# A change to a kernel

A Trainium2 kernel in raw Bass. Each change is traced through the code before it is run; then its result is given, and at the end why.

## The kernel

This version passes the check below. Parts that the changes do not touch are left out, as marked.

~~~python
import math
from contextlib import ExitStack
import concourse.bass as bass
from concourse import mybir
F32 = mybir.dt.float32
BF16 = mybir.dt.bfloat16
I32 = mybir.dt.int32
U32 = mybir.dt.uint32
U16 = mybir.dt.uint16
F32R = mybir.dt.float32r
ALU = mybir.AluOpType
ACT = mybir.ActivationFunctionType
AX = mybir.AxisListType
P = 125
D = 256
KC = D // 128
HEADS = 8
DH = D // HEADS
EPS = 1e-5
FAR = -1.0e30
ds = bass.ds
class Kit:
    def __init__(self, nc, ctx, stage):
        self.nc, self.ctx, self.stage, self.sems, self.unraised = nc, ctx, stage, [], []
        ctx.callback(self.clear)
    def start(self):
        engines = (self.nc.sync, self.nc.scalar, self.nc.vector, self.nc.tensor, self.nc.gpsimd)
        for i, sem in enumerate(self.sems):
            if not any(sem is s for s in self.unraised):
                engines[i % len(engines)].sem_inc(sem, 1)
        self.nc.all_engine_barrier()
        return self.ctx.enter_context(self.nc.Block())
    def clear(self):
        if self.sems:
            self.nc.clear_and_free_semaphores(self.sems)
            self.nc.all_engine_barrier()
    def sb(self, name, shape, dt=F32):
        return self.ctx.enter_context(self.nc.sbuf_tensor(f"{self.stage}_{name}", shape, dt))
    def share(self, *groups):
        sizes = [sum(shape if name is None else 4 * math.prod(shape[1:]) for name, shape in group) for group in groups]
        made = []
        for group, size in zip(groups, sizes):
            whole = [*group, (None, max(sizes) - size)]
            with ExitStack() as part:
                ctx = part if group is not groups[-1] else self.ctx
                took = [ctx.enter_context(self.nc.sbuf_tensor(f"{self.stage}_{name or f'gap{len(made)}_{i}'}", shape if name else [128, shape // 4], F32))
                        for i, (name, shape) in enumerate(whole) if name or shape]
                made.append([t for t, (name, _) in zip(took, [x for x in whole if x[0] or x[1]]) if name])
        return made
    def ps(self, name, shape, dt=F32):
        return self.ctx.enter_context(self.nc.psum_tensor(f"{self.stage}_{name}", shape, dt))
    def sem(self, name):
        self.sems.append(self.nc.alloc_semaphore(f"{self.stage}_{name}"))
        return self.sems[-1]
    def gather_sem(self, name):
        self.unraised.append(self.sem(name))
        return self.sems[-1]
def seen(count):
    return count + 1
class Chain:
    def __init__(self, eng, sem):
        self.eng, self.sem, self.base, self.n = eng, sem, 0, 0
    def at(self, base):
        self.base, self.n = base, 0
    def step(self, ins):
        ins.then_inc(self.sem, 1)
        self.n += 1
    def after(self):
        self.eng.wait_ge(self.sem, seen(self.base + self.n))
    def link(self, ins):
        self.step(ins)
        self.after()
def rsqrt_eps(dve, chain, out, var, tmp):
    v, t = tmp
    chain.link(dve.tensor_scalar(v, var, EPS, None, ALU.add))
    chain.link(dve.tensor_scalar(t.bitcast(I32), v.bitcast(I32), 1, None, ALU.arith_shift_right))
    chain.link(dve.tensor_scalar(out.bitcast(I32), t.bitcast(I32), -1.0, float(0x5F3759DF), ALU.mult, ALU.add))
    for _ in range(3):
        chain.link(dve.tensor_tensor(t, out, out, ALU.mult))
        chain.link(dve.tensor_tensor(t, t, v, ALU.mult))
        chain.link(dve.tensor_scalar(t, t, -0.5, 1.5, ALU.mult, ALU.add))
        if _ < 2:
            chain.link(dve.tensor_tensor(out, out, t, ALU.mult))
    chain.link(dve.tensor_tensor(out, out, t, ALU.mult))
RSQRT_STEPS = 15
AGGREGATE_STEPS = 6
def aggregate_stats(dve, chain, mean, var, stats, size):
    even, odd, dev_even, dev_odd = stats[:, :, 1], stats[:, :, 4], stats[:, :, 2], stats[:, :, 5]
    chain.step(dve.tensor_tensor(mean, even, odd, ALU.add))
    chain.step(dve.tensor_tensor(var, even, odd, ALU.subtract))
    chain.link(dve.tensor_tensor(dev_even, dev_even, dev_odd, ALU.add))
    chain.step(dve.tensor_scalar(mean, mean, 0.5, None, ALU.mult))
    chain.link(dve.scalar_tensor_tensor(out=var, in0=var, scalar=0.25, in1=var, op0=ALU.mult, op1=ALU.mult))
    chain.link(dve.scalar_tensor_tensor(out=var, in0=dev_even, scalar=1.0 / size, in1=var, op0=ALU.mult, op1=ALU.add))
def wait_apart(eng, sem, value, passed):
    eng.wait_ge(sem, value)
    eng.sem_inc(passed, 1)
def split_high(dve, high, whole):
    return dve.tensor_copy(high.bitcast(F32R), whole)
def split_rest(dve, rest, whole, high):
    return dve.tensor_tensor(rest.bitcast(F32R), whole, high, ALU.subtract)
def product_of_parts(pe, out, lhs, rhs, start, stop):
    order = ((0, 0), (0, 1), (1, 0))
    for i, (a, b) in enumerate(order):
        last = pe.matmul(out, lhs[a].bitcast(F32R), rhs[b].bitcast(F32R), start=start and i == 0, stop=stop and i == len(order) - 1)
    return last
HALVES = (slice(0, 112), slice(112, P))
def in_halves(eng, out, in_, sem):
    for part in HALVES:
        eng.dma_start(out[part], in_[part]).then_inc(sem, 16)
# ... lines 111 to 241 stand in the diff
        self.b = k % 2
        count = lambda k: layer * (n_groups // 2 + (k % 2 == 0) * (n_groups % 2)) + (k // 2) + j
        self.m = count(k)
def pipeline(eng, layer, n_groups, steps):
    depth = max(lag for lag, _ in steps)
    def turn(k, j):
        for lag, f in steps:
            g = k - lag
            if isinstance(j, int) and not 0 <= g < n_groups:
                continue
            f(Group(g + 2 * j, j, g, layer, n_groups))
    pairs = (n_groups - depth) // 2
    for k in range(depth):
        turn(k, 0)
    with eng.Fori(0, pairs, 1) as j:
        turn(depth, j)
        turn(depth + 1, j)
    for k in range(depth + 2 * pairs, n_groups + depth):
        turn(k, 0)
def mix(nc, io, dram, keep, NT):
    N = io["x"].shape[0]
    L, _, FF = io["L0_mix_W1"].shape
    NG = NT // 2
    T2 = 2 * P
    FC = FF // 128
    SCALE = float(DH) ** -0.25
    uses = (NG // 2 + NG % 2, NG // 2)
# ... lines 269 to 275 stand in the diff
            [("w1_high", [128, KC, FF]), ("w1_rest", [128, KC, FF]), ("w2_high", [128, FC, D]), ("w2_rest", [128, FC, D]),
             ("uT_high", [128, 2, FC, T2]), (None, at_w1), ("uT_rest", [128, 2, FC, T2]), (None, 4 * (4 * KC * FF // 2 - 2 * FC * T2)),
             ("hT_rest", [128, 2, KC, T2])])
        kT_all = big[:].rearrange("p t d -> p (t d)")[:, 0:KC * N].rearrange("p (k n) -> p k n", k=KC)
        extra = big[0:P]
        wq, wk, wv, wo = (k.sb(n, [128, KC, D]) for n in ("wq", "wk", "wv", "wo"))
# ... lines 282 to 288 stand in the diff
        xhat = k.sb("xhat", [P, 2, 2, D])
        hT = k.sb("hT", [128, 2, KC, T2])
        kexp = k.sb("kexp", [128, 2, KC, T2])
        kt = k.sb("kt", [P, 2, 2, D])
        vt = k.sb("vt", [P, 2, 2, D])
        kmaxs, ksums = k.sb("kmaxs", [128, KC, NG]), k.sb("ksums", [128, KC, NG])
# ... lines 295 to 309 left out
        ps = [k.ps(f"ps{i}", [128, 512]) for i in range(8)]
        def tok(bank):
            return bank[0:P, :].rearrange("p (t d) -> p t d", t=2)
        def feat(bank):
            return bank[:, 0:KC * T2].rearrange("p (k n) -> p k n", k=KC)
# ... lines 315 to 321 stand in the diff
        xhat_ready, xT_in_psum, hT_ready, h_stored = pair("xhat_ready"), pair("xT_in_psum"), pair("hT_ready"), pair("h_stored")
        k_in_psum, kmax_taken, k_copied = pair("k_in_psum"), pair("kmax_taken"), pair("k_copied")
        kbias_ready = k.sem("kbias_ready")
# ... lines 325 to 331 left out
        down_in_psum, down_taken = pair("down_in_psum"), pair("down_taken")
        bias_added = k.sem("bias_added")
        w_high_done, w_split = k.sem("w_high_done"), k.sem("w_split")
# ... lines 335 to 354 stand in the diff
                for i, name in enumerate(("ln1_g", "ln1_b")):
                    sp.dma_start(ln[:, i, :], io[f"L0_mix_{name}"][ds(l, 1)].rearrange("l (k p) -> p (l k)", p=128),
                                 allow_slow_non_contiguous=True).then_inc(wa_loaded, 16)
                sp.dma_start(bo[:], io["L0_mix_bo"][ds(l, 1)][None].broadcast_to([128, 1, D])).then_inc(wa_loaded, 16)
            def load_feed(l):
                for i, name in enumerate(("ln2_g", "ln2_b")):
                    sp.dma_start(ln[:, 2 + i, :], io[f"L0_mix_{name}"][ds(l, 1)].rearrange("l (k p) -> p (l k)", p=128),
                                 allow_slow_non_contiguous=True).then_inc(wb_loaded, 16)
                sp.dma_start(w1[:], io["L0_mix_W1"][ds(l, 1)].rearrange("l (k p) n -> p (l k) n", p=128)).then_inc(wb_loaded, 16)
                sp.dma_start(w2[:], io["L0_mix_W2"][ds(l, 1)].rearrange("l (k p) n -> p (l k) n", p=128)).then_inc(wb_loaded, 16)
                sp.dma_start(b2[:], io["L0_mix_b2"][ds(l, 1)][None].broadcast_to([P, 1, D])).then_inc(wb_loaded, 16)
                sp.dma_start(b1[:], io["L0_mix_b1"][ds(l, 1)].rearrange("l (k p) -> p (l k)", p=128),
                             allow_slow_non_contiguous=True).then_inc(wb_loaded, 16)
            def layer(l):
                wait_apart(sp, res2_done, seen(l * (NG * 2)), passed_sp)
                load_feed(l)
                def store_h(g):
                    wait_apart(sp, hT_ready[g.b], seen(g.m + 1), passed_sp)
                    sp.dma_start(dram["hT"][ds(g.i, 1)].rearrange("g p k n -> p (g k) n"), hT[:, g.b]).then_inc(h_stored[g.b], 16)
# ... lines 374 to 376 left out
                def load_h(g):
                    wait_apart(sp, v_in_psum[g.b], seen(g.m), passed_sp)
                    wait_apart(sp, q_in_psum[g.b], seen(l * uses[g.b]), passed_sp)
                    sp.dma_start(hL[:, g.b], dram["hT"][ds(g.i, 1)].rearrange("g p k n -> p (g k) n")).then_inc(h_loaded[g.b], 16)
                pipeline(sp, l, NG, [(0, load_h)])
                def load_h2(g):
                    wait_apart(sp, q_in_psum[g.b], seen(g.m), passed_sp)
                    wait_apart(sp, v_in_psum[g.b], seen((l + 1) * uses[g.b]), passed_sp)
                    sp.dma_start(hL[:, g.b], dram["hT"][ds(g.i, 1)].rearrange("g p k n -> p (g k) n")).then_inc(h_loaded2[g.b], 16)
# ... lines 386 to 400 left out
            in_halves(sp, dram["mix_out"].rearrange("(t p) d -> p t d", p=P), X, mix_stored)
            sp.wait_ge(mix_stored, seen(32))
        @block.gpsimd
        def _(pool):
# ... lines 405 to 407 left out
            pool.affine_select(out=same_head[:], in_=same_head[:], compare_op=ALU.is_ge, fill=0.0,
                               base=0, pattern=[[-DH, 4], [0, DH]], channel_multiplier=1).then_inc(const_ready, 1)
            pool.wait_ge(const_ready, seen(3))
# ... lines 411 to 417 stand in the diff
                if r:
                    pool.wait_ge(gathered[b], r * (16 * GC))
                    pool.wait_ge(got_stored[b], r * 16)
                    pool.wait_ge(got_a_ready, seen(f - GB + 1))
                for c in range(GC):
                    e = f * GC + c
                    pool.indirect_dma_start(got[:, b, c, :], None, dram["node_rows"],
                                            bass.IndirectOffsetOnAxis(ap=ie[:, e:e + 1], axis=0)).then_inc(gathered[b], 16)
            def store(f):
# ... lines 427 to 430 left out
                pool.dma_start(edge_rows[:, f * GC:(f + 1) * GC, :], got[:, b]).then_inc(got_stored[b], 16)
# ... lines 432 to 451 left out
        def layer_norm_stats(dve, chain, g):
            for t in range(2):
# ... lines 454 to 466 stand in the diff
                chain.at(dve.snap(l * per_layer))
                dve.wait_ge(res2_done, seen(l * (2 * NG)))
                aggregate_stats(dve, chain, mean[:, :, 0], var[:], stats, D)
                rsqrt_eps(dve, chain, rstd[:, :, 0], var[:], (rtmp[:, 0, :], rtmp[:, 1, :]))
                def norm(ready, done):
                    def f(g):
                        dve.wait_ge(done[g.b], seen(g.m))
                        for t in range(2):
                            last = dve.tensor_scalar(xhat[:, g.b, t:t + 1, :], X[:, ds(2 * g.i + t, 1), :], mean[:, ds(2 * g.i + t, 1), 0],
                                                     rstd[:, ds(2 * g.i + t, 1), 0], ALU.subtract, ALU.mult)
                        last.then_inc(ready[g.b], 1)
                    return f
                def key_max(g):
                    dve.wait_ge(k_copied[g.b], seen(g.m + 1))
                    dve.tensor_reduce(kmaxs[:, :, ds(g.i, 1)], kT_all[:, :, ds(g.i * T2, T2)], AX.X, ALU.max).then_inc(kmax_taken[g.b], 1)
# ... lines 482 to 488 left out
                def take_k(g):
                    dve.wait_ge(kx_in_psum[g.b], seen(g.m + 1))
                    dve.wait_ge(ctx_done[g.b], seen(g.m))
                    dve.tensor_copy(kt[:, g.b], tok(ps[g.b])).then_inc(k_ready[g.b], 1)
# ... lines 493 to 508 left out
                dve.tensor_tensor(wm[:], wm[:], bo[:].broadcast_to([128, KC, D]), ALU.add).then_inc(wm_ready, 1)
                def per_head(ap):
                    return ap.rearrange("p t (h e) -> p (t h) e", e=DH)
                def largest(g):
                    dve.wait_ge(q_in_psum[g.b], seen(g.m + 1))
                    dve.tensor_reduce(qmax[:], per_head(tok(ps[g.b])), AX.X, ALU.max).then_inc(q_max_taken[g.b], 1)
                def shift(g):
                    dve.wait_ge(q_max_taken[g.b], seen(g.m + 1))
                    dve.wait_ge(q_exped[g.b], seen(g.m))
                    dve.tensor_tensor(per_head(qs[:, g.b]), per_head(tok(ps[g.b])), qmax[:, :, None].broadcast_to([P, 2 * HEADS, DH]),
                                      ALU.subtract).then_inc(q_shifted[g.b], 1)
                def total(g):
                    dve.wait_ge(q_exped[g.b], seen(g.m + 1))
                    dve.tensor_reduce(qsum[:], per_head(qe[:, g.b]), AX.X, ALU.add).then_inc(q_summed[g.b], 1)
# ... lines 523 to 525 left out
                def normalise(g):
                    dve.wait_ge(q_inverted[g.b], seen(g.m + 1))
                    dve.tensor_tensor(per_head(qe[:, g.b]), per_head(qe[:, g.b]), qrec[:, :, None].broadcast_to([P, 2 * HEADS, DH]),
                                      ALU.mult).then_inc(q_ready[g.b], 1)
                def residual(banks, ready, taken, bias, sem):
                    def f(g):
                        c = Chain(dve, sem)
# ... lines 533 to 535 left out
                        dve.tensor_tensor(rows, tok(ps[banks + g.b]), rows, ALU.add).then_inc(taken[g.b], 1)
                        if bias is None:
                            wait_apart(dve, taken[g.b], seen(g.m + 1), passed_dve)
                        else:
                            dve.wait_ge(taken[g.b], seen(g.m + 1))
                            dve.tensor_tensor(rows, rows, bias[:].broadcast_to([P, 2, D]), ALU.add).then_inc(bias_added, 1)
                            wait_apart(dve, bias_added, seen(l * NG + g.i + 1), passed_dve)
# ... lines 543 to 545 left out
                dve.wait_ge(res1_done, seen((l + 1) * (2 * NG)))
# ... lines 547 to 562 left out
                def split_u(g):
# ... lines 564 to 567 left out
                    def rest(f):
                        dve.wait_ge(u_high_done[f], seen(n + 1))
                        pair_f = slice(2 * f, 2 * f + 2)
# ... lines 571 to 573 left out
                    for f in range(1, FC // 2):
                        high(f)
# ... lines 576 to 582 stand in the diff
        def _(pe):
            ident = keep["ident"]
            pe.wait_ge(const_ready, seen(4))
            with pe.Fori(0, L, 1) as l:
# ... lines 587 to 589 left out
                def to_features(bank, src):
                    for kc in range(KC):
                        for t in range(2):
                            last = pe.transpose(feat(bank)[:, kc, t * P:(t + 1) * P], src[:, t, kc * 128:(kc + 1) * 128], ident[0:P, 0:P])
# ... lines 594 to 600 left out
                for f in range(FC // 2):
                    pe.wait_ge(gelu_done[f], seen(l * NG))
                pe.wait_ge(wa_loaded, seen((l + 1) * (16 * 7)))
                def x_transposes(g):
                    pe.wait_ge(xhat_ready[g.b], seen(g.m + 1))
                    pe.wait_ge(hT_ready[g.b], seen(g.m))
                    to_features(ps[g.b], xhat[:, g.b]).then_inc(xT_in_psum[g.b], 1)
# ... lines 608 to 620 left out
                def kv(g):
# ... lines 622 to 629 left out
                    by_node(ps[2 + g.b], hL[:, g.b], wv).then_inc(v_in_psum[g.b], 1)
# ... lines 631 to 646 left out
                def q_transposes(g):
                    pe.wait_ge(q_ready[g.b], seen(g.m + 1))
                    pe.wait_ge(qT_ready[g.b], seen(g.m))
                    to_features(ps[2 + g.b], qe[:, g.b]).then_inc(qT_in_psum[g.b], 1)
                def queries(g):
                    pe.wait_ge(h_loaded2[g.b], seen((g.m + 1) * 16))
                    pe.wait_ge(q_shifted[g.b], seen(g.m))
                    by_node(ps[g.b], hL[:, g.b], wq).then_inc(q_in_psum[g.b], 1)
                def attend(g):
# ... lines 656 to 658 left out
                    by_node(ps[6 + g.b], qT[:, g.b], wm).then_inc(attn_in_psum[g.b], 1)
# ... lines 660 to 664 left out
                def x1_transposes(g):
                    pe.wait_ge(xhat2_ready[g.b], seen(g.m + 1))
                    pe.wait_ge(h2T_ready[g.b], seen(g.m))
                    to_features(ps[g.b], xhat[:, g.b]).then_inc(x1T_in_psum[g.b], 1)
# ... lines 669 to 693 left out
        def _(act):
            with act.Fori(0, L, 1) as l:
# ... lines 696 to 699 left out
                for f in range(FC // 2):
                    act.wait_ge(up_in_psum[f], seen(l * NG))
                all_of(down_in_psum, l)
                def take_hT(which, in_psum, done, ready):
                    def f(g):
                        act.wait_ge(in_psum[g.b], seen(g.m + 1))
                        done(g)
                        for kc in range(KC):
                            last = act.activation(hT[:, g.b, kc, :], feat(ps[g.b])[:, kc, :], ACT.Identity,
                                                  bias=ln[:, which + 1, kc:kc + 1], scale=ln[:, which, kc:kc + 1])
# ... lines 710 to 714 left out
                def copy_k(g):
                    act.wait_ge(k_in_psum[g.b], seen(g.m + 1))
                    act.activation(kT_all[:, :, ds(g.i * T2, T2)], feat(ps[2 + g.b]), ACT.Copy).then_inc(k_copied[g.b], 1)
# ... lines 718 to 728 left out
                def take_v(g):
                    act.wait_ge(v_in_psum[g.b], seen(g.m + 1))
                    act.wait_ge(ctx_done[g.b], seen(g.m))
                    act.activation(vt[:, g.b], tok(ps[2 + g.b]), ACT.Copy).then_inc(v_ready[g.b], 1)
# ... lines 733 to 735 left out
                def take_qT(g):
                    act.wait_ge(qT_in_psum[g.b], seen(g.m + 1))
                    act.wait_ge(attn_in_psum[g.b], seen(g.m))
                    act.activation(qT[:, g.b], feat(ps[2 + g.b]), ACT.Copy).then_inc(qT_ready[g.b], 1)
                def exp_q(g):
                    act.wait_ge(q_shifted[g.b], seen(g.m + 1))
                    act.wait_ge(qT_in_psum[g.b], seen(g.m))
                    act.activation(qe[:, g.b], qs[:, g.b], ACT.Exp, scale=SCALE).then_inc(q_exped[g.b], 1)
# ... lines 744 to 760 left out
def segments(nc, io, dram, keep, NT, plan_steps):
    N = io["x"].shape[0]
    E = io["src"].shape[0]
# ... lines 764 to 766 left out
    SP_ = 110
    SC = plan_steps // SP_
    with ExitStack() as ctx:
# ... lines 770 to 795 left out
        step = k.sb("step", [SP_, SC])
# ... lines 797 to 865 left out
        def _(dve):
# ... lines 867 to 931 left out
            a_node = keep["a_node"]
# ... lines 933 to 945 left out
def aggregate(nc, io, dram, keep, NT, plan_steps):
    W = D + HEADS
    R = 4
    with ExitStack() as ctx:
# ... lines 950 to 968 left out
        ident_ready, dst_loaded, rows_loaded = k.sem("ident_ready"), ring("dst_loaded"), ring("rows_loaded")
# ... lines 970 to 979 left out
        def in_turns(eng, parts):
# ... lines 981 to 983 left out
            def turns(i, j, n):
# ... lines 985 to 988 left out
                for b in range(n):
                    for (lag, f, field), to in zip(parts, regs):
                        step = i + b - lag
# ... lines 992 to 1023 left out
            dve.tensor_tensor(z_own[:], keep["a_node"][:, :, 0:HEADS], keep["a_node"][:, :, HEADS:], ALU.add).then_inc(z_own_done, 1)
# ... lines 1025 to 1029 left out
            dve.tensor_copy(ident_bf[:], keep["ident"][:]).then_inc(ident_ready, 1)
# ... lines 1031 to 1061 left out
            def transposes(r, b):
                pe.wait_ge(sel_bf_ready[b], seen(r + 1))
                pe.wait_ge(*before(selT_ready, r, b, 2))
                for c in range(4):
                    last = pe.transpose(ps_selT[b % 2][:, c, :], sel_bf[:, b, c, :], ident_bf[:])
                last.then_inc(selT_in_psum[b], 1)
# ... lines 1068 to 1102 left out
def combine_and_route(nc, io, dram, keep, NT, CAP, SLOTS):
    N = io["x"].shape[0]
# ... lines 1105 to 1108 left out
    with ExitStack() as ctx:
# ... lines 1110 to 1112 left out
        base = k.sb("base", [P, NT, D])
        den = k.sb("den", [P, NT, HEADS])
        vecs = k.sb("vecs", [P, 3, D])
        mean, gain, vtmp = k.sb("mean", [P, D]), k.sb("gain", [P, D]), k.sb("vtmp", [P, 2, D])
# ... lines 1117 to 1119 left out
        stats, ln_mean, ln_var, rstd, rtmp = k.sb("stats", [P, NT, 6]), k.sb("ln_mean", [P, NT, 1]), k.sb("ln_var", [P, NT]), k.sb("rstd", [P, NT, 1]), k.sb("rtmp", [P, 2, NT])
# ... lines 1121 to 1129 left out
        ps_t = [k.ps(f"ps_t{b}", [128, 4, 128])[:, 0:KC, 0:P] for b in range(2)]
# ... lines 1131 to 1140 left out
        def _(sp):
# ... lines 1142 to 1150 left out
            done, pieces = 0, 0
# ... lines 1152 to 1268 left out
                        last = pe.transpose(ps_t[b][:, kc, :], h_tile[:, b, kc * 128:(kc + 1) * 128], keep["ident"][0:P, 0:P])
# ... lines 1270 to 1280 left out
        def _(act):
            act.wait_ge(n["centred"], seen(1))
            act.activation(rows[:, :, 0:D], acc[:, :, 0:D], ACT.Square).then_inc(n["squared"], 1)
            with act.Fori(0, NT // 2, 1) as g:
                for b in range(2):
                    act.wait_ge(n["h_ready"], seen(2 * g + b + 1))
                    act.wait_ge(hT_in_psum[b], seen(g))
                    act.activation(h_tile[:, b, None, :], rows[:, ds(2 * g + b, 1), 0:D], ACT.Copy).then_inc(h_copied[b], 1)
                for b in range(2):
                    act.wait_ge(hT_in_psum[b], seen(g + 1))
                    act.wait_ge(gate_done[b], seen(g))
                    act.activation(hT[:, b], ps_t[b], ACT.Copy).then_inc(hT_ready[b], 1)
            act.wait_ge(n["e_in"], seen(1))
            act.activation(e[:], logits[:], ACT.Exp).then_inc(n["e_out"], 1)
def experts(nc, io, dram, keep, TILE, SLOTS):
# ... lines 1296 to 1301 left out
    with ExitStack() as ctx:
# ... lines 1303 to 1307 left out
        tok, tokT = k.sb("tok", [TILE, 2, 2, D]), k.sb("tokT", [128, 2, KC, T2])
# ... lines 1309 to 1312 left out
        ps_t = [k.ps(f"ps_t{b}", [128, 512])[:, 0:KC * T2].rearrange("p (k n) -> p k n", k=KC) for b in range(2)]
# ... lines 1314 to 1316 left out
        w_loaded, tok_loaded, tokT_in_psum, tokT_ready = pair("w_loaded"), pair("tok_loaded"), pair("tokT_in_psum"), pair("tokT_ready")
# ... lines 1318 to 1348 left out
        def _(sp):
            def load(c):
                sp.wait_ge(tokT_in_psum[c.b], seen(c.m))
                sp.dma_start(tok[:, c.b], buf[ds(c.i, 1)].rearrange("c p t d -> p (c t) d")).then_inc(tok_loaded[c.b], 16)
            def store(c):
                sp.wait_ge(y_ready[c.b], seen(c.m + 1))
                sp.dma_start(ybuf[ds(c.i, 1)].rearrange("c p t d -> p (c t) d"), y[:, c.b]).then_inc(y_stored[c.b], 16)
# ... lines 1356 to 1359 left out
        def _(dve):
            def take(c):
                dve.wait_ge(y_in_psum[c.b], seen(c.m + 1))
                dve.wait_ge(y_stored[c.b], seen(c.m * 16))
                dve.tensor_tensor(y[:, c.b], ps_y[c.b], b2[:, c.wb].broadcast_to([TILE, 2, D]), ALU.add).then_inc(y_ready[c.b], 1)
            def split_weights(x, r):
                slot, uses = x % 2, r + x // 2
                dve.wait_ge(w_loaded[slot], seen((uses + 1) * 64))
# ... lines 1368 to 1399 left out
            def transposes(c):
                pe.wait_ge(tok_loaded[c.b], seen((c.m + 1) * 16))
                pe.wait_ge(tokT_ready[c.b], seen(c.m))
                for kc in range(KC):
                    for t in range(2):
                        last = pe.transpose(ps_t[c.b][:, kc, t * TILE:(t + 1) * TILE], tok[:, c.b, t, kc * 128:(kc + 1) * 128], keep["ident"][0:TILE, 0:TILE])
                last.then_inc(tokT_in_psum[c.b], 1)
# ... lines 1407 to 1428 left out
        def _(act):
            def load_weights(x, slot, before):
# ... lines 1431 to 1433 left out
                act.dma_start(w1[:, slot], io["L0_ffn_w1"][one].rearrange("x (k p) n -> p (x k) n", p=128)).then_inc(w_loaded[slot], 16)
                act.dma_start(w2[:, slot], io["L0_ffn_w2"][one].rearrange("x (k p) n -> p (x k) n", p=128)).then_inc(w_loaded[slot], 16)
                act.dma_start(b1[:, slot], io["L0_ffn_b1"][one].rearrange("x (k p) -> p (x k)", p=128),
                              allow_slow_non_contiguous=True).then_inc(w_loaded[slot], 16)
                act.dma_start(b2[:, slot], io["L0_ffn_b2"][one][None].broadcast_to([TILE, 1, D])).then_inc(w_loaded[slot], 16)
# ... lines 1439 to 1442 left out
            def take_T(c):
                act.wait_ge(tokT_in_psum[c.b], seen(c.m + 1))
                act.activation(tokT[:, c.b], ps_t[c.b], ACT.Copy).then_inc(tokT_ready[c.b], 1)
            def relu(c):
                act.wait_ge(w_loaded[c.wb], seen((c.wm + 1) * 64))
# ... lines 1448 to 1455 left out
def collect(nc, io, dram, keep, NT, out):
    LARGEST = 3.4028234663852886e38
    with ExitStack() as ctx:
# ... lines 1459 to 1461 left out
        n = {name: k.sem(name) for name in ("x1_loaded", "stored")}
        gathered = [k.gather_sem(f"gathered{i}") for i in range(NT // 2)]
        done = k.sem("done")
# ... lines 1465 to 1469 left out
        def _(sp):
# ... lines 1471 to 1474 left out
            sp.wait_ge(n["stored"], seen(NT // 2 * 32))
# ... lines 1476 to 1496 left out
def graph_block_kernel(nc, io, out):
    N = io["x"].shape[0]
    NT = N // P
    E = io["src"].shape[0]
    NX = io["L0_ffn_gate_w"].shape[1]
    CAP = max(1, -(-5 * N // (4 * NX)))
    TILE = -(-CAP // 8)
    SLOTS = 8 * TILE
    plan_steps = -(-(E // 512 + NT) // 110) * 110
    def scratch(name, shape, dt=F32):
# ... lines 1507 to 1513 stand in the diff
        "scan": scratch("scan_dram", (E, HEADS)),
        "carry": scratch("carry_dram", (P, HEADS)),
        "rowptr": scratch("rowptr_dram", (N + 1,)),
        "plan": scratch("plan_dram", (2, plan_steps), I32),
        "edge_rows": scratch("edge_rows_dram", (E + 512, D + HEADS)),
        "dst_pad": scratch("dst_pad_dram", (E + 512,), U16),
        "x_plus_xn": scratch("x_plus_xn_dram", (N, D)),
        "x1": scratch("x1_dram", (N, D)),
        "buf": scratch("buf_dram", (NX * SLOTS, D)),
        "ybuf": scratch("ybuf_dram", (NX * SLOTS, D)),
        "hT": scratch("hT_dram", (NT // 2, 128, KC, 2 * P)),
    }
    with ExitStack() as ctx:
        k = Kit(nc, ctx, "keep")
        keep = {
            "ident": k.sb("ident", [128, 128]),
            "a_node": k.sb("a_node", [P, NT, 2 * HEADS]),
            "m_node": k.sb("m_node", [P, NT, HEADS]),
            "pair_parts": k.sb("pair_parts", [P, NT, 3, 2 * HEADS], BF16),
            "plan": k.sb("plan", [4, 2, plan_steps + 8], I32),
# ... lines 1534 to 1541 stand in the diff
            keep["acc"] = held.sb("acc", [P, NT, D + HEADS])
            keep["self"] = held.sb("self", [P, NT, D + HEADS])
# ... lines 1544 to 1562 left out
~~~

## The check

Each version is built for the chip and then run in the instruction-level simulator with its race detector on. The run must end, and the outputs must be finite and agree with the reference within bounds. A version can fail by a data race, a semaphore race, a deadlock, NaN or inf, wrong values, a read of memory that it has not written, or a refusal by the build. The simulator fills memory that was never written with NaN and refuses most reads of bytes that still belong to an earlier tile. The race detector takes semaphore waits and drains, with what follows from them, as order. Queue order serves between TensorE's matmuls and transposes, except in the row-tile case below; on another engine it does not order a compute instruction's write after an earlier compute instruction's read, whatever the distance. It also counts as data races, when nothing orders them, two engines on one PSUM bank and 32-partition quadrant, reads included; two matmuls from different row tiles of one tiling mode into one bank and quadrant; and two Pool instructions in which different Q7 cores both read or both write the same 16 partitions, the cores being counted from each operand's start partition. A wait on an engine's compute instruction covers its earlier compute instructions. Most reads of SBUF or PSUM bytes last written under another tensor's name are refused, padding included.

## Change 1, to the kernel above

~~~diff
--- before.py
+++ after.py
@@ -111,131 +111,177 @@
 def row(vec, parts):
     return vec.rearrange("(a n) -> a n", a=1).broadcast_to([parts, vec.shape[0]])
 def prepare(nc, io, dram, keep, NT):
+    W2 = D + 2 * HEADS
+    CUTS = (0, NT // 5, 3 * NT // 5, NT)
+    PARTS = list(zip(CUTS, CUTS[1:]))
+    SHARE = 2 * NT // 5
+    STORE = NT // 5
+    RT, RH, RX = 3, 4, 3
     with ExitStack() as ctx:
         k = Kit(nc, ctx, "prep")
-        x_all = k.sb("x_all", [P, NT, D])
-        x_twice = k.sb("x_twice", [P, NT, D])
-        stats = k.sb("stats", [P, NT, 6])
-        mean, var = k.sb("mean", [P, NT, 1]), k.sb("var", [P, NT])
-        rstd = k.sb("rstd", [P, NT, 1])
+        X, stats, ie = keep["X"], keep["stats"], keep["ie"]
+        x = k.sb("x", [P, NT, D])
+        raw = k.sb("raw", [P, NT, 6])
+        mean, var = k.sb("mean", [P, NT]), k.sb("var", [P, NT])
+        rstd, shift = k.sb("rstd", [P, NT]), k.sb("shift", [P, NT])
         rtmp = k.sb("rtmp", [P, 2, NT])
-        w = k.sb("w", [128, KC, D + 2 * HEADS])
+        w = k.sb("w", [128, KC, W2])
         att = k.sb("att", [128, 2, D])
         w_att = k.sb("w_att", [128, KC, 2, D])
-        xn_tile = k.sb("xn_tile", [P, 2, D])
-        xnT = k.sb("xnT", [128, 2, KC, P])
-        table = k.sb("table", [P, NT, D + 2 * HEADS])
-        ps_t = [k.ps(f"ps_t{b}", [128, KC, P]) for b in range(2)]
-        ps_h = [k.ps(f"ps_h{b}", [P, 512]) for b in range(2)]
-        x_loaded, w_loaded = k.sem("x_loaded"), k.sem("w_loaded")
-        ident_zero, ident_ready = k.sem("ident_zero"), k.sem("ident_ready")
-        dve_done = k.sem("dve_done")
-        w_ready = k.sem("w_ready")
-        xn_ready = k.sem("xn_ready")
-        xn_copied = [k.sem(f"xn_copied{b}") for b in range(2)]
-        xnT_in_psum = [k.sem(f"xnT_in_psum{b}") for b in range(2)]
-        xnT_ready = [k.sem(f"xnT_ready{b}") for b in range(2)]
-        xh_in_psum = [k.sem(f"xh_in_psum{b}") for b in range(2)]
-        xh_ready = [k.sem(f"xh_ready{b}") for b in range(2)]
-        ad_kept, x_copied, sum_ready = k.sem("ad_kept"), k.sem("x_copied"), k.sem("sum_ready")
-        stored, edges_copied, pad_ready = k.sem("stored"), k.sem("edges_copied"), k.sem("pad_ready")
+        xnT = k.sb("xnT", [128, RX, KC, P])
+        table = k.sb("table", [P, NT, W2])
+        ps_t = [k.ps(f"ps_t{b}", [128, 4, 128])[:, 0:KC, 0:P] for b in range(RT)]
+        ps_h = [k.ps(f"ps_h{b}", [P, 512]) for b in range(RH)]
         pad = k.sb("pad", [1, 512], U16)
         E = io["src"].shape[0]
         dst, dst_short = k.sb("dst", [P, E // P], I32), k.sb("dst_short", [P, E // P], U16)
-        dst_loaded, dst_ready = k.sem("dst_loaded"), k.sem("dst_ready")
+        x_loaded = [k.sem(f"x_loaded{g}") for g in range(len(PARTS))]
+        w_loaded, w_ready = k.sem("w_loaded"), k.sem("w_ready")
+        ident_zero, ident_ready, pad_ready = k.sem("ident_zero"), k.sem("ident_ready"), k.sem("pad_ready")
+        dve_done, shift_ready = k.sem("dve_done"), k.sem("shift_ready")
+        xn_ready, xnT_in_psum, xnT_ready, xh_in_psum = (k.sem(n) for n in ("xn_ready", "xnT_in_psum", "xnT_ready", "xh_in_psum"))
+        rows_by_act, rows_by_dve = k.sem("rows_by_act"), k.sem("rows_by_dve")
+        sum_ready, xn_counted, ad_kept = k.sem("sum_ready"), k.sem("xn_counted"), k.sem("ad_kept")
+        sums_stored, nodes_stored, edges_copied, pad_stored = (k.sem(n) for n in ("sums_stored", "nodes_stored", "edges_copied", "pad_stored"))
+        dst_loaded, dst_ready, src_loaded = k.sem("dst_loaded"), k.sem("dst_ready"), k.sem("src_loaded")
         block = k.start()
+        def by_act(t):
+            return t < SHARE
+        def wait_rows(eng, t):
+            if by_act(t):
+                eng.wait_ge(rows_by_act, seen(t + 1))
+            else:
+                eng.wait_ge(rows_by_dve, seen(t - SHARE + 1))
         @block.sync
         def _(sp):
+            x_v = io["x"].rearrange("(t p) d -> p t d", p=P)
+            sums_v = dram["x_plus_xn"].rearrange("(t p) d -> p t d", p=P)
+            nodes_v = dram["node_rows"].rearrange("(t p) d -> p t d", p=P)
+            for g, (a, b) in enumerate(PARTS):
+                in_halves(sp, x[:, a:b, :], x_v[:, a:b, :], x_loaded[g])
             in_halves(sp, dst, io["dst"].rearrange("(p c) -> p c", p=P), dst_loaded)
-            sp.dma_start(w[:, :, 0:D], io["L0_gnn_W"].rearrange("(k p) d -> p k d", p=128)).then_inc(w_loaded, 16)
-            for i, name in enumerate(("L0_gnn_att_src", "L0_gnn_att_dst")):
-                sp.dma_start(att[:, i, :], row(io[name].rearrange("h d -> (h d)"), 128)).then_inc(w_loaded, 16)
-            in_halves(sp, x_all, io["x"].rearrange("(t p) d -> p t d", p=P), x_loaded)
+            in_halves(sp, ie, dram["src"], src_loaded)
+            def store_sums(g):
+                a, b = PARTS[g]
+                sp.wait_ge(sum_ready, seen(g + 1))
+                in_halves(sp, sums_v[:, a:b, :], x[:, a:b, :], sums_stored)
+            def store_nodes(i):
+                a, b = i * STORE, (i + 1) * STORE
+                wait_rows(sp, b - 1)
+                in_halves(sp, nodes_v[:, a:b, :], table[:, a:b, 0:D + HEADS], nodes_stored)
+            store_sums(0)
+            store_nodes(0)
+            store_sums(1)
+            store_nodes(1)
             sp.wait_ge(dst_ready, seen(1))
             in_halves(sp, dram["dst_pad"][0:E].rearrange("(p c) -> p c", p=P), dst_short, edges_copied)
             sp.wait_ge(pad_ready, seen(1))
             sp.dma_start(dram["dst_pad"][E:E + 512].rearrange("(a c) -> a c", a=1), pad[:]).then_inc(edges_copied, 16)
-            sp.wait_ge(xn_ready, seen(NT))
-            in_halves(sp, dram["res"][0].rearrange("(t p) d -> p t d", p=P), x_all, stored)
-            for b in range(2):
-                sp.wait_ge(xh_ready[b], seen(NT // 2))
-            sp.wait_ge(sum_ready, seen(1))
-            in_halves(sp, dram["node_rows"].rearrange("(t p) d -> p t d", p=P), table[:, :, 0:D + HEADS], stored)
-            in_halves(sp, dram["x_plus_xn"].rearrange("(t p) d -> p t d", p=P), x_twice, stored)
-            sp.wait_ge(stored, seen(96))
-            sp.dma_start(dram["edge_rows"][E:E + 512, :], dram["node_rows"][0:512, :]).then_inc(stored, 16)
-            sp.wait_ge(stored, seen(112))
+            store_sums(2)
+            store_nodes(2)
+            sp.wait_ge(nodes_stored, seen(32 * -(-512 // (STORE * P))))
+            sp.dma_start(dram["edge_rows"][E:E + 512, :], dram["node_rows"][0:512, :]).then_inc(pad_stored, 16)
+            store_nodes(3)
+            store_nodes(4)
+            sp.wait_ge(pad_stored, seen(16))
             sp.wait_ge(edges_copied, seen(48))
+            sp.wait_ge(src_loaded, seen(32))
+            sp.wait_ge(sums_stored, seen(32 * len(PARTS)))
+            sp.wait_ge(nodes_stored, seen(32 * 5))
         @block.gpsimd
         def _(pool):
-            pool.memset(pad[:], 1 << 14).then_inc(pad_ready, 1)
             pool.memset(keep["ident"][:], 0.0).then_inc(ident_zero, 1)
             pool.wait_ge(ident_zero, seen(1))
             pool.affine_select(out=keep["ident"][:], in_=keep["ident"][:], compare_op=ALU.not_equal, fill=1.0,
                                base=0, pattern=[[-1, 128]], channel_multiplier=1).then_inc(ident_ready, 1)
+            pool.memset(pad[:], 1 << 14).then_inc(pad_ready, 1)
+            for g, (a, b) in enumerate(PARTS):
+                pool.wait_ge(xn_ready, seen(b))
+                pool.tensor_tensor(x[:, a:b, :], x[:, a:b, :], X[:, a:b, :], ALU.add).then_inc(sum_ready, 1)
         @block.vector
         def _(dve):
             chain = Chain(dve, dve_done)
+            dve.wait_ge(w_loaded, seen(48))
+            chain.step(dve.tensor_tensor(w_att[:, :, 0, :], w[:, :, 0:D], att[:, 0:1, :].broadcast_to([128, KC, D]), ALU.mult))
+            chain.link(dve.tensor_tensor(w_att[:, :, 1, :], w[:, :, 0:D], att[:, 1:2, :].broadcast_to([128, KC, D]), ALU.mult))
+            for kc in range(KC):
+                dve.tensor_reduce(w[:, kc, D:W2], w_att[:, kc].rearrange("p a (h e) -> p (a h) e", e=DH), AX.X, ALU.add).then_inc(w_ready, 1)
+            for g, (a, b) in enumerate(PARTS):
+                part = slice(a, b)
+                dve.wait_ge(x_loaded[g], seen(32))
+                for t in range(a, b):
+                    chain.step(dve.bn_stats(raw[:, t, :], x[:, t, :]))
+                chain.after()
+                aggregate_stats(dve, chain, mean[:, part], var[:, part], raw[:, part, :], D)
+                rsqrt_eps(dve, chain, rstd[:, part], var[:, part], (rtmp[:, 0, part], rtmp[:, 1, part]))
+                dve.scalar_tensor_tensor(out=shift[:, part], in0=mean[:, part], scalar=-1.0, in1=rstd[:, part],
+                                         op0=ALU.mult, op1=ALU.mult).then_inc(shift_ready, 1)
             dve.wait_ge(dst_loaded, seen(32))
             dve.tensor_copy(dst_short[:], dst[:]).then_inc(dst_ready, 1)
-            dve.wait_ge(w_loaded, seen(48))
-            chain.link(dve.tensor_tensor(w_att[:, :, 0, :], w[:, :, 0:D], att[:, 0:1, :].broadcast_to([128, KC, D]), ALU.mult))
-            chain.link(dve.tensor_tensor(w_att[:, :, 1, :], w[:, :, 0:D], att[:, 1:2, :].broadcast_to([128, KC, D]), ALU.mult))
-            for kc in range(KC):
-                dve.tensor_reduce(w[:, kc, D:D + 2 * HEADS], w_att[:, kc].rearrange("p a (h e) -> p (a h) e", e=DH),
-                                  AX.X, ALU.add).then_inc(w_ready, 1)
-            dve.wait_ge(x_loaded, seen(32))
-            dve.tensor_copy(x_twice[:], x_all[:]).then_inc(x_copied, 1)
-            base = chain.n
-            with dve.Fori(0, NT, 1) as t:
-                dve.bn_stats(stats[:, ds(t, 1), :], x_all[:, ds(t, 1), :]).then_inc(dve_done, 1)
-            dve.wait_ge(dve_done, seen(base + NT))
-            chain.at(base + NT)
-            aggregate_stats(dve, chain, mean[:, :, 0], var[:], stats, D)
-            rsqrt_eps(dve, chain, rstd[:, :, 0], var[:], (rtmp[:, 0, :], rtmp[:, 1, :]))
-            with dve.Fori(0, NT, 1) as t:
-                dve.tensor_scalar(x_all[:, ds(t, 1), :], x_all[:, ds(t, 1), :], mean[:, ds(t, 1), 0], rstd[:, ds(t, 1), 0],
-                                  ALU.subtract, ALU.mult).then_inc(xn_ready, 1)
-            dve.wait_ge(x_copied, seen(1))
-            dve.wait_ge(xn_ready, seen(NT))
-            dve.tensor_tensor(x_twice[:], x_twice[:], x_all[:], ALU.add).then_inc(sum_ready, 1)
-            with dve.Fori(0, NT // 2, 1) as g:
-                for b in range(2):
-                    dve.wait_ge(xh_in_psum[b], seen(g + 1))
-                    dve.tensor_copy(table[:, ds(2 * g + b, 1), :], ps_h[b][:, None, 0:D + 2 * HEADS]).then_inc(xh_ready[b], 1)
-            for b in range(2):
-                dve.wait_ge(xh_ready[b], seen(NT // 2))
-            dve.tensor_copy(keep["a_node"][:], table[:, :, D:D + 2 * HEADS]).then_inc(ad_kept, 1)
+            def count_xn(t):
+                dve.wait_ge(xn_ready, seen(t + 1))
+                dve.bn_stats(stats[:, t, :], X[:, t, :]).then_inc(xn_counted, 1)
+            done = 0
+            for t in range(SHARE, NT):
+                while done * (NT - SHARE) < (t - SHARE + 1) * NT and done < t + 1:
+                    count_xn(done)
+                    done += 1
+                dve.wait_ge(xh_in_psum, seen(t + 1))
+                dve.tensor_copy(table[:, t, :], ps_h[t % RH][:, 0:W2]).then_inc(rows_by_dve, 1)
+            for t in range(done, NT):
+                count_xn(t)
+            wait_rows(dve, SHARE - 1)
+            wait_rows(dve, NT - 1)
+            dve.tensor_copy(keep["a_node"][:], table[:, :, D:W2]).then_inc(ad_kept, 1)
         @block.tensor
         def _(pe):
             pe.wait_ge(ident_ready, seen(1))
-            pe.wait_ge(w_ready, seen(KC))
-            with pe.Fori(0, NT // 2, 1) as g:
-                for b in range(2):
-                    pe.wait_ge(xn_copied[b], seen(g + 1))
-                    pe.wait_ge(xnT_ready[b], seen(g))
-                    for kc in range(KC):
-                        last = pe.transpose(ps_t[b][:, kc, :], xn_tile[:, b, kc * 128:(kc + 1) * 128],
-                                            keep["ident"][0:P, 0:P])
-                    last.then_inc(xnT_in_psum[b], 1)
-                for b in range(2):
-                    pe.wait_ge(xnT_ready[b], seen(g + 1))
-                    pe.wait_ge(xh_ready[b], seen(g))
-                    for kc in range(KC):
-                        last = pe.matmul(ps_h[b][:, 0:D + 2 * HEADS], xnT[:, b, kc, :], w[:, kc, :],
-                                         start=(kc == 0), stop=(kc == KC - 1))
-                    last.then_inc(xh_in_psum[b], 1)
+            def transposes(t):
+                pe.wait_ge(xn_ready, seen(t + 1))
+                if t >= RT:
+                    pe.wait_ge(xnT_ready, seen(t - RT + 1))
+                for kc in range(KC):
+                    last = pe.transpose(ps_t[t % RT][:, kc, :], X[:, t, kc * 128:(kc + 1) * 128], keep["ident"][0:P, 0:P])
+                last.then_inc(xnT_in_psum, 1)
+            def project(t):
+                pe.wait_ge(xnT_ready, seen(t + 1))
+                if t == 0:
+                    pe.wait_ge(w_ready, seen(KC))
+                if t >= RH:
+                    wait_rows(pe, t - RH)
+                for kc in range(KC):
+                    last = pe.matmul(ps_h[t % RH][:, 0:W2], xnT[:, t % RX, kc, :], w[:, kc, :], start=(kc == 0), stop=(kc == KC - 1))
+                last.then_inc(xh_in_psum, 1)
+            for s in range(NT + 2):
+                if s < NT:
+                    transposes(s)
+                if s >= 2:
+                    project(s - 2)
         @block.scalar
         def _(act):
-            with act.Fori(0, NT // 2, 1) as g:
-                for b in range(2):
-                    act.wait_ge(xn_ready, seen(2 * g + b + 1))
-                    act.wait_ge(xnT_in_psum[b], seen(g))
-                    act.activation(xn_tile[:, b, :], x_all[:, ds(2 * g + b, 1), :], ACT.Copy).then_inc(xn_copied[b], 1)
-                for b in range(2):
-                    act.wait_ge(xnT_in_psum[b], seen(g + 1))
-                    act.wait_ge(xh_in_psum[b], seen(g))
-                    act.activation(xnT[:, b], ps_t[b][:], ACT.Copy).then_inc(xnT_ready[b], 1)
+            act.dma_start(w[:, :, 0:D], io["L0_gnn_W"].rearrange("(k p) d -> p k d", p=128)).then_inc(w_loaded, 16)
+            for i, name in enumerate(("L0_gnn_att_src", "L0_gnn_att_dst")):
+                act.dma_start(att[:, i, :], row(io[name].rearrange("h d -> (h d)"), 128)).then_inc(w_loaded, 16)
+            def normalise(t):
+                g = next(i for i, (a, b) in enumerate(PARTS) if a <= t < b)
+                if t == PARTS[g][0]:
+                    act.wait_ge(shift_ready, seen(g + 1))
+                act.activation(X[:, t, :], x[:, t, :], ACT.Identity, bias=shift[:, t:t + 1], scale=rstd[:, t:t + 1]).then_inc(xn_ready, 1)
+            def take_T(t):
+                act.wait_ge(xnT_in_psum, seen(t + 1))
+                if t >= RX:
+                    act.wait_ge(xh_in_psum, seen(t - RX + 1))
+                act.activation(xnT[:, t % RX], ps_t[t % RT], ACT.Copy).then_inc(xnT_ready, 1)
+            def take_rows(t):
+                act.wait_ge(xh_in_psum, seen(t + 1))
+                act.activation(table[:, t, :], ps_h[t % RH][:, 0:W2], ACT.Copy).then_inc(rows_by_act, 1)
+            for s in range(NT + 4):
+                if s < NT:
+                    normalise(s)
+                if 1 <= s <= NT:
+                    take_T(s - 1)
+                if s >= 4 and by_act(s - 4):
+                    take_rows(s - 4)
 class Group:
     def __init__(self, i, j, k, layer, n_groups):
         self.i = i
@@ -269,7 +315,7 @@
     E_LOCAL = dram["src"].shape[1]
     with ExitStack() as ctx:
         k = Kit(nc, ctx, "mix")
-        X = k.sb("X", [P, NT, D])
+        X, stats, ie = keep["X"], keep["stats"], keep["ie"]
         at_w1 = 4 * (NT * D - 4 * KC * FF - 2 * FC * T2)
         (big, w1, w2, hL), (w1_high, w1_rest, w2_high, w2_rest, uT_high, uT_rest, hT_rest) = k.share(
             [("big", [128, NT, D]), ("w1", [128, KC, FF]), ("w2", [128, FC, D]), ("hL", [128, 2, KC, T2])],
@@ -282,7 +328,6 @@
         ln = k.sb("ln", [128, 4, KC])
         bo, b2 = k.sb("bo", [128, 1, D]), k.sb("b2", [P, 1, D])
         b1 = k.sb("b1", [128, FC])
-        stats = k.sb("stats", [P, NT, 6])
         mean, var = k.sb("mean", [P, NT, 1]), k.sb("var", [P, NT])
         rstd = k.sb("rstd", [P, NT, 1])
         rtmp = k.sb("rtmp", [P, 2, NT])
@@ -315,7 +360,7 @@
         pair = lambda name: [k.sem(f"{name}{b}") for b in range(2)]
         x_loaded = k.sem("x_loaded")
         wa_loaded, wb_loaded = k.sem("wa_loaded"), k.sem("wb_loaded")
-        dve_done, stats0_done = k.sem("dve_done"), k.sem("stats0_done")
+        dve_done = k.sem("dve_done")
         res1_done, res2_done = k.sem("res1_done"), k.sem("res2_done")
         q_max_taken, q_summed, q_inverted = pair("q_max_taken"), pair("q_summed"), pair("q_inverted")
         const_ready = k.sem("const_ready")
@@ -335,20 +380,16 @@
         h_high_done, h_split = pair("h_high_done"), pair("h_split")
         u_high_done, u_split = ([k.sem(f"{n}{f}") for f in range(FC // 2)] for n in ("u_high_done", "u_split"))
         mix_stored = k.sem("mix_stored")
-        ie = k.sb("src_idx", [P, E_LOCAL], U32)
         GC = 8
         GB = 3
         got = k.sb("got", [P, GB, GC, D + HEADS])
         got_a = k.sb("got_a", [P, 2, GB, GC, HEADS])
         got_a_ready = k.sem("got_a_ready")
-        src_loaded = k.sem("src_loaded")
         gathered, got_stored = ([k.gather_sem(f"{n}{b}") for b in range(GB)] for n in ("gathered", "got_stored"))
         got_a_stored = k.gather_sem("got_a_stored")
         block = k.start()
         @block.sync
         def _(sp):
-            in_halves(sp, ie, dram["src"], src_loaded)
-            in_halves(sp, X, dram["res"][0].rearrange("(t p) d -> p t d", p=P), x_loaded)
             def load_first(l):
                 for tile, name in ((wk, "Wk"), (wv, "Wv"), (wq, "Wq"), (wo, "Wo")):
                     sp.dma_start(tile[:], io[f"L0_mix_{name}"][ds(l, 1)].rearrange("l (k p) n -> p (l k) n", p=128)).then_inc(wa_loaded, 16)
@@ -411,7 +452,6 @@
             pool.affine_select(out=same_head[:], in_=same_head[:], compare_op=ALU.is_ge, fill=0.0,
                                base=DH - 1, pattern=[[DH, 4], [0, DH]], channel_multiplier=-1).then_inc(const_ready, 1)
             edge_rows = dram["edge_rows"][0:P * E_LOCAL, :].rearrange("(p c) w -> p c w", p=P)
-            pool.wait_ge(src_loaded, seen(32))
             fills = E_LOCAL // GC
             def gather(f):
                 r, b = f // GB, f % GB
@@ -454,13 +494,6 @@
                 chain.step(dve.bn_stats(stats[:, ds(2 * g.i + t, 1), :], X[:, ds(2 * g.i + t, 1), :]))
         @block.vector
         def _(dve):
-            dve.wait_ge(x_loaded, seen(32))
-            stats0 = Chain(dve, stats0_done)
-            def first_stats(g):
-                stats0.at(g.i * 2)
-                layer_norm_stats(dve, stats0, g)
-            pipeline(dve, 0, NG, [(0, first_stats)])
-            dve.wait_ge(stats0_done, seen(2 * NG))
             chain = Chain(dve, dve_done)
             per_layer = 2 * (AGGREGATE_STEPS + RSQRT_STEPS) + 6
             with dve.Fori(0, L, 1) as l:
@@ -576,7 +609,7 @@
                         rest(f - 1)
                     rest(FC // 2 - 1)
                 pipeline(dve, l, NG, [(0, norm(xhat2_ready, x1T_in_psum)), (1, split_h), (4, residual(6, down_in_psum, down_taken, b2, res2_done)), (2, split_u)])
-            dve.wait_ge(x_loaded, seen(64))
+            dve.wait_ge(x_loaded, seen(32))
             dve.wait_ge(res2_done, seen(L * NG * 2))
             dve.tensor_tensor(X[:], X[:], extra, ALU.add).then_inc(out_ready, 1)
         @block.tensor
@@ -1507,7 +1540,6 @@
         return nc.dram_tensor(name, shape, dt, kind="Internal").ap()
     dram = {
         "src": io["src"].bitcast(U32).rearrange("(p c) -> p c", p=P),
-        "res": scratch("res_dram", (1, N, D)),
         "mix_out": scratch("mix_dram", (N, D)),
         "node_rows": scratch("node_rows_dram", (N, D + HEADS)),
         "a_edge": scratch("a_edge_dram", (P, E // P * HEADS)),
@@ -1534,8 +1566,13 @@
             "slot": k.sb("slot", [P, NT], U32),
             "weight": k.sb("weight", [P, NT]),
         }
-        prepare(nc, io, dram, keep, NT)
-        mix(nc, io, dram, keep, NT)
+        with ExitStack() as span:
+            tokens = Kit(nc, span, "tok")
+            keep["X"] = tokens.sb("X", [P, NT, D])
+            keep["stats"] = tokens.sb("stats", [P, NT, 6])
+            keep["ie"] = tokens.sb("ie", [P, E // P], U32)
+            prepare(nc, io, dram, keep, NT)
+            mix(nc, io, dram, keep, NT)
         segments(nc, io, dram, keep, NT, plan_steps)
         with ExitStack() as span:
             held = Kit(nc, span, "graph")
~~~

### Trace

1. Hunks in diff order:
   - `prepare` is rewritten. X, stats and ie come from `keep`. x is cut into three PARTS. There are 3 `ps_t` and 4 `ps_h` banks, new semaphores, and stores cut into five `store_nodes` and three `store_sums`.
   - `mix` takes X, stats and ie from `keep` and drops its own tiles, `stats0_done`, `src_loaded`, both loads and the first statistics.
   - `x_loaded` goes from 64 to 32.
   - `res_dram` is removed.
   - A `tok` Kit now spans `prepare` and `mix`.

2. Sizes. N is not printed. For worked trips take NT = 40: CUTS (0, 8, 24, 40), SHARE 16, STORE 8. The share sum `NT * D - 4 * KC * FF - 2 * FC * T2` must not be negative and FC must be at least 2, so NT is at least 12. The five stores cover all rows only when 5 divides NT.

3. PSUM. `ps_t` is [128, 4, 128] fp32, 2 KiB, one bank each; `ps_h` is [P, 512], one bank each. 3 + 4 = 7 of 8 banks. Each product is 272 columns in one bank. SBUF: `x`, X and `table` replace `x_all`, `x_twice` and `table`, so `prepare` hardly grows, and in `mix` the three tiles only move.

4. Does DVE's statistics chain hold? `chain.step(dve.bn_stats(raw[:, t, :], x[:, t, :]))` runs 8 times for part 0, then `chain.after()` waits on all of them. `aggregate_stats` and `rsqrt_eps` both end in a link, and then `shift` is written with `shift_ready`. ACT waits `seen(g + 1)` at t = 0, 8 and 24, which also covers the earlier rstd. Before that, `w_att` is linked before `tensor_reduce`, and PE's first product waits `w_ready` at KC. Closed.

5. May Pool overwrite x in place? `pool.wait_ge(xn_ready, seen(b))` follows ACT's reads of tiles up to b. ACT itself waited on `shift_ready`, behind DVE's `bn_stats` reads of that part. The SP store of x waits on `sum_ready`. The operands are SBUF fp32 and parts are disjoint, so Pool is legal and ordered here.

6. Rings, by hand.
   - `transposes(3)` reuses `ps_t[0]` and waits `xnT_ready` at 1, which is `take_T(0)`.
   - `take_T(3)` reuses xnT slot 0 and waits `xh_in_psum` at 1.
   - `project(4)` reuses `ps_h[0]` and waits `rows_by_act` at 1.
   - `project(20)` reuses the bank of row 16 and waits `rows_by_dve` at 1.

   Every bank passes from PE to one reader and back under a wait, so no two engines share a bank at once.

7. Can the turns lock? ACT at turn s does `normalise(s)`, `take_T(s-1)`, `take_rows(s-4)`; PE does `transposes(s)`, `project(s-2)`. `project(4)`, at PE turn 6, needs `take_rows(0)`, at ACT turn 4, which needs `project(0)`, PE turn 2. `take_T(3)`, ACT turn 4, needs `transposes(3)` and `project(0)`. DVE at t = 16 counts tiles 0 and 1; the test `done < t + 1` never makes it wait for a tile beyond t. At t = 39 the bound is 24 * 40 = 960, so `done` reaches 40 and the tail loop is empty. No cycle.

8. The loads. Each `x_loaded[g]` gets exactly 32 and is waited at 32. `w_loaded` gets three DMAs, 48, waited at 48. `src_loaded`, `dst_loaded` and `edges_copied` are each waited at their full total. Closed.

9. SP's stores and the pad copy. In order SP issues `store_nodes(0)`, `store_nodes(1)`, later `store_nodes(2)`, all counting on `nodes_stored`. Each is two DMAs through `in_halves`, so 32. Between them SP waits on `sum_ready`, the rows semaphores, `dst_ready` and `pad_ready`, never on `nodes_stored`. Then comes `sp.wait_ge(nodes_stored, seen(32 * -(-512 // (STORE * P))))`. With STORE 8, 512 rows fit in 1000, so the wait is for 32 DMA increments while 96 may be in flight.

10. Is it enough that store 0 was issued first on the same queue? The Trainium skill's page on DMA says completion is not FIFO per issuing engine and that two in-flight DMAs sharing one semaphore can fill each other's count. HWDGE even writes 16 − k at once for a DMA on k engines, and a 13-partition half (112 to 124) has few engines. So 32 can be made of increments from stores 1 and 2, with part of store 0 not landed. The suspicion does not close.

11. What depends on it? The next line reads `dram["node_rows"][0:512, :]` into `edge_rows`. Those rows are written by `store_nodes(0)`, both halves. Earlier the same copy stood after `sp.wait_ge(stored, seen(96))`, the total of everything then issued, so the count was unambiguous. Now a partial value of a shared count is the only order between the write and the read.

12. Does another NT rescue it? STORE of 3 or 4 gives a wait of 64 with 96 issued; STORE of 5 or more gives 32. Only STORE = 2 gives 96, at NT 12 or 14, and there `store_nodes` would stop at row tile 10. So the wait is short of what is issued for every size that the stores cover.

13. The remaining totals: `sums_stored` is waited at 96 after three stores, `nodes_stored` at 160 after five, `pad_stored` at 16. These are full totals and close.

14. `mix`. X is written by ACT, stats by `bn_stats`, and ie by the DMA, each under its `tok` name, before the first read. SP waits on `src_loaded` in `prepare`, which replaces Pool's removed wait. `x_loaded` loses the 32 of the removed X load, matching 64 to 32. `xn_counted` has no printed waiter, so stats crosses to `mix` by the end of the block and the barrier in `clear`. The `Kit` for `tok` has no semaphores, so its `clear` does nothing.

15. Weighing. Compute rings, banks and counts close. The one fault is the partial wait on `nodes_stored` while three stores share it: different increments can meet it. The unordered DRAM read of `node_rows` is its consequence, so a data race report is the second possibility. The forecast is a semaphore race at that wait. The doubt left is whether the detector takes one queue's DMAs as ordered.

Verdict before the run: it fails with a semaphore race (chance of passing: 16 in 100).

### Result

The version failed with a semaphore race.

~~~text
SemaphoreRace: SP (I-123) waits for semaphore $120 prep_nodes_stored >= 33, which can be met by SP (I-103) (incremented it to 17), SP (I-104) (incremented it to 33) and also by SP (I-120) (incremented it to 81), SP (I-121) (incremented it to 97): on hardware the wait may pass after either.
~~~

## Trying a fix

Steps 9 to 11 found it: on `prep_nodes_stored`, >= 33 is `seen(32)`. Values 17 and 33 fit `store_nodes(0)`'s halves, 81 and 97 `store_nodes(2)`'s. The wait must count all 96 increments issued before it; that also covers store 0.

~~~diff
--- before.py
+++ after.py
@@ -180,5 +180,5 @@
             store_sums(2)
             store_nodes(2)
-            sp.wait_ge(nodes_stored, seen(32 * -(-512 // (STORE * P))))
+            sp.wait_ge(nodes_stored, seen(32 * 3))
             sp.dma_start(dram["edge_rows"][E:E + 512, :], dram["node_rows"][0:512, :]).then_inc(pad_stored, 16)
             store_nodes(3)
~~~

Three stores of two DMAs give 96, so only all six can meet the wait. Stores 3 and 4 come after it, and the final 160 is unchanged. Rows 0 to 511 lie in store 0, so the pad copy's read becomes ordered. No semaphore or space is added, and the stores do not depend on the pad copy, so no cycle arises. The risk left is a second fault, hidden so far, in the rewritten `prepare` or in `mix`. Chance of passing: 88 in 100.

The patched version passed the check.

The pass confirms that a full count of 96 removes the race; the patched version was not run on a chip. The patch cures the fault but adds more order than needed: the pad copy and stores 3 and 4 now also wait for stores 1 and 2, whose rows that copy does not read. "The wait must count all 96 increments" is too strict: a semaphore for store 0 alone, waited at its own total, would also do.

## Why change 1 failed

The deciding rule is in the message and on the Trainium skill's DMA page: DMAs in flight on one semaphore fill each other's counts, and completion is not FIFO per issuing engine. By that page a chip could be harmed: the pad copy could read rows of store 0 before they land (not run). Before the change, `sp.wait_ge(stored, seen(96))` waited for everything issued on `stored`.

The trace in hindsight. The trace's forecast was right. Steps 9 and 10 decided it: 32 increments awaited, 96 possibly in flight on one semaphore.

One clause is false. Step 10 says that a 13-partition half "has few engines"; the engine count k is the largest number up to 16 that divides the slowest dimension of both sides, here 13, so 13 engines carry that half and only 16 − 13 = 3 increments are written at once. The conclusion is untouched, since increments of stores 1 and 2 can still fill the count. Step 12 holds: at STORE 2 the wait is 32 * ceil(512 / 250) = 32 * 3 = 96, and with the even NT that the `NT // 2` loops need, 12 and 14 are the sizes from 12 up where `NT // 5` is 2.

The result settles step 15's doubt for this wait: being on one queue does not by itself order the increments of stores 0, 1 and 2 on `nodes_stored` for the detector. The message's threshold of 33 confirms STORE of at least 5. NT = 40 was an assumption; the message fits it.

To carry over. When several DMAs raise one semaphore, compare each partial wait with everything already issued on it; a wait for less than that total does not show which DMA landed, unless the increments it leaves out are ordered after those it counts, as when the later DMA is issued only after a full wait for the earlier one.
